# A change to a kernel

A Trainium2 kernel in Tile for eight cores. Each change is traced through the code before it is run; then its result is given, and at the end why.

## The inputs

From the reference program:

~~~python
kernel_name = 'mk_recurrent_d1_jaxref_r4_ec451e'
_drawn_inputs = setup_float32
def setup_float32(seed: int=0):
    np.random.seed(seed)
    _w = jnp.asarray
    def _L0_attn_setup():
        import jax, jax.numpy as jnp
        import numpy as np
        B, S, D = (4, 512, 256)
        key = jax.random.key(0)
        kx, kq, kk, kv = jax.random.split(key, 4)
        bound = float(np.sqrt(6.0 / (D + D)))
        return {'x': jax.random.normal(kx, (B, S, D), dtype=jnp.float32), 'WQ': jax.random.uniform(kq, (D, D), jnp.float32, -bound, bound), 'WK': jax.random.uniform(kk, (D, D), jnp.float32, -bound, bound), 'WV': jax.random.uniform(kv, (D, D), jnp.float32, -bound, bound)}
    _L0_attn_in = _L0_attn_setup()
    def _L0_ffn_setup():
        import jax, jax.numpy as jnp
        import numpy as np
        E = 8
        G = 4
        LG = 2
        TOPK = 2
        ROUTE_SCALE = 1.0
        def _grouped_mm(x, w, counts):
            counts = counts.astype(jnp.int32)
            if hasattr(jax.lax, 'ragged_dot'):
                return jax.lax.ragged_dot(x, w, counts)
            offs = jnp.cumsum(counts)
            eid = jnp.searchsorted(offs, jnp.arange(x.shape[0]), side='right')
            oh = jax.nn.one_hot(eid, w.shape[0], dtype=x.dtype)
            return jnp.einsum('nd,ne,edh->nh', x, oh, w)
        key = jax.random.key(0)
        ks = jax.random.split(key, 8)
        bs, slen, dim, hid, shid = (2, 512, 256, 128, 256)
        std = 0.02
        return {'x': jax.random.normal(ks[0], (bs, slen, dim), jnp.float32), 'w_gate': jax.random.normal(ks[1], (E, dim), jnp.float32) * std, 'w1': jax.random.normal(ks[2], (E, dim, hid), jnp.float32) * std, 'w2': jax.random.normal(ks[3], (E, hid, dim), jnp.float32) * std, 'w3': jax.random.normal(ks[4], (E, dim, hid), jnp.float32) * std, 'sw1': jax.random.normal(ks[5], (shid, dim), jnp.float32) * std, 'sw2': jax.random.normal(ks[6], (dim, shid), jnp.float32) * std, 'sw3': jax.random.normal(ks[7], (shid, dim), jnp.float32) * std, 'expert_bias': jnp.zeros((E,), jnp.float32)}
    _L0_ffn_in = _L0_ffn_setup()
    _d = {'L0_attn_x': _L0_attn_in['x'], 'L0_attn_WQ': _L0_attn_in['WQ'], 'L0_attn_WK': _L0_attn_in['WK'], 'L0_attn_WV': _L0_attn_in['WV'], 'L0_ffn_w_gate': _L0_ffn_in['w_gate'], 'L0_ffn_w1': _L0_ffn_in['w1'], 'L0_ffn_w2': _L0_ffn_in['w2'], 'L0_ffn_w3': _L0_ffn_in['w3'], 'L0_ffn_sw1': _L0_ffn_in['sw1'], 'L0_ffn_sw2': _L0_ffn_in['sw2'], 'L0_ffn_sw3': _L0_ffn_in['sw3'], 'L0_ffn_expert_bias': _L0_ffn_in['expert_bias']}
    _x0 = _d['L0_attn_x']
    _d['L0_attn_x'] = jax.random.normal(jax.random.fold_in(jax.random.key(0), 1), (8, 512, 256), dtype=_x0.dtype)
    del _x0
    return _d
def setup_float32(seed=0):
    import zlib
    import numpy as np
    out = dict(_drawn_inputs(seed))
    spreads = {'L0_ffn_expert_bias': (0.0, 0.8)}
    factors = {'L0_attn_WQ': 8.0,
     'L0_attn_WK': 8.0,
     'L0_attn_WV': 8.0,
     'L0_ffn_w_gate': 8.0,
     'L0_ffn_w1': 8.0,
     'L0_ffn_w2': 8.0,
     'L0_ffn_w3': 8.0,
     'L0_ffn_sw1': 8.0,
     'L0_ffn_sw2': 8.0,
     'L0_ffn_sw3': 8.0}
    for name, (base, spread) in spreads.items():
        noise = np.random.default_rng([zlib.crc32(name.encode()), seed]).standard_normal(out[name].shape)
        drawn = base * np.exp(spread * noise) if base else spread * noise
        out[name] = jnp.asarray(drawn.astype(out[name].dtype))
    for name, factor in factors.items():
        out[name] = (out[name] * factor).astype(out[name].dtype)
    return out
def setup_inputs():
    return {k: jnp.asarray(v).astype(jnp.bfloat16) for k, v in setup_float32(0).items()}
~~~

## The kernel

This version passes the check below. Lines that stand in the diff are not repeated here, as marked.

~~~python
# ... lines 1 to 3 stand in the diff
    get_dma_mask_from_physical,
    logical_to_physical_core_id,
)
from concourse.masks import make_causal_mask, make_identity
BF = mybir.dt.bfloat16
F32 = mybir.dt.float32
AF = mybir.ActivationFunctionType
OP = mybir.AluOpType
AX = mybir.AxisListType
ET = mybir.EngineType
# ... lines 14 to 19 stand in the diff
    return bass.AP(ap.tensor, ap.offset + off, [list(ap.ap[0])] + [list(d) for d in dims])
def kernel(tc, ins, outs):
    nc = tc.nc
# ... lines 23 to 38 stand in the diff
            return sm.tile([128, 512], F32, name="sm_t")
        xt = [T(f"xt{i}", [128, 2, 256]) for i in range(2)]
        xr = x[0].rearrange("(h t p) d -> h p t d", h=2, p=128)
# ... lines 42 to 48 stand in the diff
            t = T(name, [128, 2, 256])
            dma.dma_start(out=t[:], in_=ins[key].rearrange("(k p) n -> p k n", p=128))
            return t
        WQ = wload("WQ", "L0_attn_WQ")
        WK = wload("WK", "L0_attn_WK")
        sw1 = wload("sw1", "L0_ffn_sw1")
        sw3 = wload("sw3", "L0_ffn_sw3")
        WV = wload("WV", "L0_attn_WV")
        sw2 = wload("sw2", "L0_ffn_sw2")
        w1 = T("w1", [128, 8, 2, 128])
        dma.dma_start(out=w1[:], in_=ins["L0_ffn_w1"].rearrange("g (p k) h -> p g k h", k=2))
        w3 = T("w3", [128, 8, 2, 128])
        dma.dma_start(out=w3[:], in_=ins["L0_ffn_w3"].rearrange("g (p k) h -> p g k h", k=2))
        w2 = T("w2", [128, 8, 256])
# ... lines 63 to 132 stand in the diff
                    pe.transpose(pxt[:, k * 512 + t * 128:k * 512 + (t + 1) * 128],
# ... lines 134 to 193 stand in the diff
        ve = T("ve", [128, 4, 8, 7])
        dve.tensor_tensor(out=ve[:], in0=view(wea, 0, [[105, 4], [7, 8], [1, 7]]),
                          in1=view(wea, 13, [[105, 4], [7, 8], [6, 7]]), op=OP.subtract)
        re = T("re", [128, 4, 8], F32)
        dve.tensor_reduce(out=re[:], in_=ve[:], axis=AX.X, op=OP.add)
# ... lines 199 to 224 stand in the diff
            for (W, D) in ((WQ, QT), (WK, KT)):
                p = pmm()
                for k in range(2):
                    pe.matmul(p[:], lhsT=W[:, k, m * 128:(m + 1) * 128], rhs=xnT[:, k, :], start=(k == 0), stop=(k == 1))
# ... lines 229 to 235 stand in the diff
            for t in (2 * h, 2 * h + 1):
                for k in range(2):
# ... lines 238 to 259 stand in the diff
                pe.matmul(p[:, 0:n], lhsT=QT[:, m, t * 128:(t + 1) * 128], rhs=KT[:, m, 0:n], start=(m == 0), stop=False)
# ... lines 261 to 295 stand in the diff
                pe.matmul(pB[:, 8 * g:8 * g + 8], lhsT=w3[:, g, k, :], rhs=x8[:, k, :], start=(k == 0), stop=(k == 1))
# ... lines 297 to 315 stand in the diff
            for j in range(4):
# ... lines 317 to 322 stand in the diff
        H = T("H", [128, 64])
        dve.tensor_tensor(out=H[:], in0=pC[:, 0:64], in1=B[:], op=OP.mult)
# ... lines 325 to 363 stand in the diff
~~~

## The check

Each version is built for the chip and then run in the instruction-level simulator with its race detector on. The run must end, and the outputs must be finite and agree with the reference within bounds. A version can fail by a data race, a semaphore race, a deadlock, NaN or inf, wrong values, a read of memory that it has not written, or a refusal by the build. The simulator fills memory that was never written with NaN and refuses most reads of bytes that still belong to an earlier tile. Tile gives a tile its slot at its first write; tiles of one tag take their slots in the order in which the code first writes them, while other ready work may be reordered; a deadlock over slots is found when the kernel is built.

## Change 1, to the kernel above

~~~diff
--- before.py
+++ after.py
@@ -1,3 +1,4 @@
+from contextlib import ExitStack
 from concourse import bass, mybir
 from concourse.libnrt import (
     PhysicalAddress,
@@ -14,6 +15,7 @@
 GROUPS = [list(range(8))]
 BIG = 1e30
 PADV = -3e38
+ORDER = (1, 2, 3, 0)
 def input_shard_spec():
     return {"L0_attn_x": (("core_a", "core_b", "hbm"), None, None)}
 def view(ap, off, dims):
@@ -23,16 +25,16 @@
     x = ins["L0_attn_x"]
     out = outs[0]
     dma, act, dve, pe, pool = nc.sync, nc.scalar, nc.vector, nc.tensor, nc.gpsimd
-    from contextlib import ExitStack
     with ExitStack() as es:
         sb = es.enter_context(tc.sbuf_pool(name="sb", bufs=1))
         tp = es.enter_context(tc.psum_pool(name="tp", bufs=2))
         mm = es.enter_context(tc.psum_pool(name="mm", bufs=4))
         sm = es.enter_context(tc.psum_pool(name="sm", bufs=2))
+        es.enter_context(tc.manual_schedule(engines={ET.PE, ET.Activation, ET.DVE, ET.Pool}))
         def T(name, shape, dt=BF):
             return sb.tile(shape, dt, name=name)
-        def ptp(dt=BF, cols=1024):
-            return tp.tile([128, cols], dt, name="tp_t")
+        def ptp():
+            return tp.tile([128, 1024], BF, name="tp_t")
         def pmm():
             return mm.tile([128, 512], F32, name="mm_t")
         def psm():
@@ -42,7 +44,7 @@
         dma.dma_start(out=xt[0][:], in_=xr[0])
         act.dma_start(out=xt[1][:], in_=xr[1])
         wg = T("wg", [8, 256])
-        dma.dma_start(out=wg[:], in_=ins["L0_ffn_w_gate"][:, :])
+        pool.dma_start(out=wg[:], in_=ins["L0_ffn_w_gate"][:, :])
         bias = T("bias", [128, 8])
         act.dma_start(out=bias[:], in_=ins["L0_ffn_expert_bias"][:].partition_broadcast(128))
         def wload(name, key):
@@ -63,70 +65,58 @@
         dma.dma_start(out=w2[:], in_=ins["L0_ffn_w2"].rearrange("g h d -> h g d"))
         def xtile(t):
             return xt[t // 2][:, t % 2, :]
+        ones = T("ones", [128, 512])
+        dve.memset(ones[:], 1.0)
         ident = T("ident", [128, 128])
         make_identity(nc, ident[:])
-        cmean = T("cmean", [128, 128])
-        pool.memset(cmean[:], 1.0 / 256)
-        ones = T("ones", [128, 1])
-        pool.memset(ones[:], 1.0)
-        ones8 = T("ones8", [8, 128], F32)
-        pool.memset(ones8[:], 1.0)
-        gp = T("gp", [128, 4, 7], F32)
-        pool.memset(gp[:], PADV)
+        warm = pmm()
+        for _ in range(6):
+            pe.matmul(warm[:], lhsT=ones[:, 0:128], rhs=ones[:], start=True, stop=True)
+        gp = T("gp", [128, 4, 10], F32)
+        dve.memset(gp[:], PADV)
+        Lg = T("Lg", [128, 4, 4, 7])
+        dve.memset(Lg[:], -1.5)
         mp = T("mp", [128, 4, 15], F32)
-        pool.memset(mp[:], PADV)
-        Wg = T("Wg", [128, 4, 21])
-        pool.memset(Wg[:], 1.0)
+        dve.memset(mp[:], PADV)
         We = T("We", [128, 4, 105])
-        pool.memset(We[:], 1.0)
+        dve.memset(We[:], 1.0)
         kk = T("kk", [128, 2, 8], F32)
-        pool.memset(kk[:, 0, :], -7.0)
-        pool.memset(kk[:, 1, :], -6.0)
+        dve.memset(kk[:, 0, :], -7.0)
+        dve.memset(kk[:, 1, :], -6.0)
+        geb = T("geb", [128, 8, 9])
+        dve.memset(geb[:], 1.0)
+        sel8 = T("sel8", [64, 8])
+        zero64 = T("zero64", [64, 8], F32)
+        dve.memset(zero64[:], 0.0)
+        Z = T("Z", [128, 2, 120])
+        dve.memset(Z[:], 0.0)
+        with nc.allow_low_precision("0/1 selection"):
+            dve.tensor_reduce(out=sel8[:], in_=ident[0:64, 0:64].rearrange("p (r e) -> p e r", e=8), axis=AX.X, op=OP.add)
+        TRI = T("TRI", [64, 8], F32)
+        dve.tensor_tensor_scan(out=TRI[:], data0=sel8[:], data1=zero64[:], initial=0.0, op0=OP.add, op1=OP.add)
+        pos = T("pos", [128, 8], F32)
+        pool.iota(pos[:], pattern=[[256, 4], [1, 2]], base=0, channel_multiplier=2, allow_small_or_imprecise_dtypes=True)
+        soff = T("soff", [8, 8], F32)
+        pool.iota(soff[:], pattern=[[-128, 8]], base=0, channel_multiplier=0, allow_small_or_imprecise_dtypes=True)
+        pool.affine_select(out=soff[:], in_=soff[:], compare_op=OP.is_le, fill=0.0, base=0, pattern=[[0, 8]],
+                           channel_multiplier=1)
         cmask = T("cmask", [128, 128])
         make_causal_mask(nc, cmask[:], mask_val=-BIG)
-        pos = T("pos", [128, 8], F32)
-        pool.iota(pos[:], pattern=[[256, 4], [1, 2]], base=0, channel_multiplier=2,
-                  allow_small_or_imprecise_dtypes=True)
-        soff = T("soff", [1, 8, 8], F32)
-        pool.iota(soff[:], pattern=[[-128, 8], [0, 8]], base=0, channel_multiplier=0,
-                  allow_small_or_imprecise_dtypes=True)
-        Z = T("Z", [128, 2, 120])
-        pool.memset(Z[:], 0.0)
-        Rsend = T("Rsend", [8, 8, 256])
-        pool.memset(Rsend[:], 0.0)
-        geb = T("geb", [128, 8, 9])
-        pool.memset(geb[:], 1.0)
-        zero1 = T("zero1", [1, 8], F32)
-        pool.memset(zero1[:], 0.0)
-        sel = T("sel", [64, 128])
-        pool.memset(sel[:], 0.0)
-        with nc.allow_low_precision("0/1 selection"):
-            dve.tensor_reduce(out=sel[:, 0:8], in_=ident[0:64, 0:64].rearrange("p (r e) -> p e r", e=8),
-                              axis=AX.X, op=OP.add)
+        Rall = T("Rall", [64, 256])
+        pool.memset(Rall[:], 0.0)
         a8 = T("a8", [8, 8, 256])
-        recv = T("recv", [8, 8], F32)
-        Rall = T("Rall", [64, 256])
+        recv = T("recv", [64, 1], F32)
         ev = [T(f"ev{q}", [128, 8, 256]) for q in range(4)]
         cc = es.enter_context(
             tc.collective(replica_groups=GROUPS, shared_outs=[a8[:], recv[:], Rall[:]] + [e[:] for e in ev], sems=7)
         )
-        wgT = ptp()
-        for k in range(2):
-            pe.transpose(wgT[:, k * 8:k * 8 + 8], wg[:, k * 128:(k + 1) * 128], ident[0:8, 0:8])
-        wgs = T("wgs", [128, 2, 8])
-        dve.tensor_copy(wgs[:], wgT[:, 0:16].rearrange("p (k e) -> p k e", k=2))
-        wm = psm()
-        for k in range(2):
-            pe.matmul(wm[:, 0:8], lhsT=cmean[:], rhs=wgs[:, k, :], start=(k == 0), stop=(k == 1))
-        wgc = T("wgc", [128, 2, 8], F32)
-        dve.tensor_tensor(out=wgc[:], in0=wgs[:], in1=wm[:, 0:8].unsqueeze(1).to_broadcast([128, 2, 8]), op=OP.subtract)
-        whi = T("whi", [128, 2, 8])
-        dve.tensor_copy(whi[:], wgc[:])
-        wlo = T("wlo", [128, 2, 8])
-        dve.tensor_tensor(out=wlo[:], in0=wgc[:], in1=whi[:], op=OP.subtract)
         xT = T("xT", [128, 2, 512])
         pxt = ptp()
         lg = psm()
+        st = T("st", [128, 4, 6], F32)
+        mv = T("mv", [128, 4, 2], F32)
+        wgT = ptp()
+        wgs = T("wgs", [128, 2, 8])
         for h in range(2):
             for t in (2 * h, 2 * h + 1):
                 for k in range(2):
@@ -134,60 +124,81 @@
                                  xtile(t)[:, k * 128:(k + 1) * 128], ident[:])
             act.copy(xT[:, :, h * 256:(h + 1) * 256],
                      pxt[:].rearrange("p (k s) -> p k s", k=2)[:, :, h * 256:(h + 1) * 256])
-            for t in (2 * h, 2 * h + 1):
-                n = 0
-                for w in (whi, wlo):
-                    for k in range(2):
-                        pe.matmul(lg[:, t * 8:t * 8 + 8], lhsT=xT[:, k, t * 128:(t + 1) * 128], rhs=w[:, k, :],
-                                  start=(n == 0), stop=(n == 3))
-                        n += 1
-        st = T("st", [128, 4, 6], F32)
-        mv = T("mv", [128, 4, 2], F32)
+            if h == 0:
+                for k in range(2):
+                    pe.transpose(wgT[:, k * 8:k * 8 + 8], wg[:, k * 128:(k + 1) * 128], ident[0:8, 0:8])
+        dve.bn_stats(out=st[:, 0, :], in_=xtile(0))
+        dve.bn_stats(out=st[:, 1, :], in_=xtile(1))
+        dve.tensor_copy(wgs[:], wgT[:, 0:16].rearrange("p (k e) -> p k e", k=2))
+        dve.bn_stats(out=st[:, 2, :], in_=xtile(2))
+        dve.bn_aggr(out=mv[:, 0, :], in_=st[:, 0, :])
+        dve.bn_stats(out=st[:, 3, :], in_=xtile(3))
+        dve.bn_aggr(out=mv[:, 1, :], in_=st[:, 1, :])
+        dve.bn_aggr(out=mv[:, 2, :], in_=st[:, 2, :])
+        dve.bn_aggr(out=mv[:, 3, :], in_=st[:, 3, :])
+        for k in range(2):
+            pe.matmul(lg[:, 64:72], lhsT=ones[:, 0:128], rhs=wgs[:, k, :], start=(k == 0), stop=(k == 1))
+        for t in range(4):
+            for k in range(2):
+                pe.matmul(lg[:, t * 8:t * 8 + 8], lhsT=xT[:, k, t * 128:(t + 1) * 128], rhs=wgs[:, k, :],
+                          start=(k == 0), stop=(k == 1))
         rstd = T("rstd", [128, 4], F32)
+        nmr = T("nmr", [128, 4], F32)
         xn = T("xn", [128, 4, 256])
+        pool.tensor_scalar(out=rstd[:], in0=mv[:, :, 1], scalar1=1e-5, scalar2=-0.5, op0=OP.add, op1=OP.pow)
+        def bc8(ap4):
+            return ap4.unsqueeze(2).to_broadcast([128, 4, 8])
+        lg3 = lg[:, 0:32].rearrange("p (t e) -> p t e", t=4)
+        tm = T("tm", [128, 4, 8], F32)
+        dve.tensor_tensor(out=tm[:], in0=view(lg[:], 64, [[0, 4], [1, 8]]), in1=bc8(mv[:, :, 0]), op=OP.mult)
+        d1 = T("d1", [128, 4, 8], F32)
+        dve.tensor_tensor(out=d1[:], in0=lg3, in1=tm[:], op=OP.subtract)
+        mx = T("mx", [128, 4], F32)
+        dve.tensor_reduce(out=mx[:], in_=d1[:], axis=AX.X, op=OP.max)
+        dve.scalar_tensor_tensor(out=nmr[:], in0=mv[:, :, 0], scalar=-1.0, in1=rstd[:], op0=OP.mult, op1=OP.mult)
+        d2 = T("d2", [128, 4, 8], F32)
         for t in range(4):
-            dve.bn_stats(out=st[:, t, :], in_=xtile(t))
-            dve.bn_aggr(out=mv[:, t, :], in_=st[:, t, :])
-        lnv = T("lnv", [128, 4], F32)
-        eps = T("eps", [128, 1], F32)
-        pool.memset(eps[:], 1e-5)
-        act.activation(out=lnv[:], in_=mv[:, :, 1], func=AF.Ln, bias=eps[:])
-        act.activation(out=rstd[:], in_=lnv[:], func=AF.Exp, scale=-0.5)
+            dve.tensor_scalar(out=d2[:, t, :], in0=d1[:, t, :], scalar1=mx[:, t:t + 1], scalar2=rstd[:, t:t + 1],
+                              op0=OP.subtract, op1=OP.mult)
+        ex = T("ex", [128, 4, 8], F32)
+        act.activation(out=ex[:], in_=d2[:], func=AF.Exp)
+        pxn = ptp()
+        xnT = T("xnT", [128, 2, 512])
+        def xn_transpose(t):
+            for k in range(2):
+                pe.transpose(pxn[:, k * 512 + t * 128:k * 512 + (t + 1) * 128],
+                             xn[:, t, k * 128:(k + 1) * 128], ident[:])
+        pool.tensor_scalar(out=xn[:, 3, :], in0=xtile(3), scalar1=mv[:, 3, 0:1], scalar2=rstd[:, 3:4],
+                           op0=OP.subtract, op1=OP.mult)
+        dve.tensor_scalar(out=xn[:, 0, :], in0=xtile(0), scalar1=mv[:, 0, 0:1], scalar2=rstd[:, 0:1],
+                          op0=OP.subtract, op1=OP.mult)
+        for t in (1, 2):
+            act.activation(out=xn[:, t, :], in_=xtile(t), func=AF.Identity, scale=rstd[:, t:t + 1], bias=nmr[:, t:t + 1])
         for t in range(4):
-            eng = dve if t < 2 else pool
-            eng.tensor_scalar(out=xn[:, t, :], in0=xtile(t), scalar1=mv[:, t, 0:1], scalar2=rstd[:, t:t + 1],
-                              op0=OP.subtract, op1=OP.mult)
+            xn_transpose(t)
+        for h in range(2):
+            act.copy(xnT[:, :, h * 256:(h + 1) * 256],
+                     pxn[:].rearrange("p (k s) -> p k s", k=2)[:, :, h * 256:(h + 1) * 256])
         inc = cc.remote_dma_broadcast_einops(a8[:], xn[0:8, 0, :], remote_sem=cc.sems[0], repeat="R p f -> S p R f")
         cc.wait_inc(cc.sems[0], inc, acquire=[a8[:]])
-        lg3 = lg[:, 0:32].rearrange("p (t e) -> p t e", t=4)
-        mx = T("mx", [128, 4], F32)
-        dve.tensor_reduce(out=mx[:], in_=lg3, axis=AX.X, op=OP.max)
-        d1 = T("d1", [128, 4, 8], F32)
-        dve.tensor_tensor(out=d1[:], in0=lg3, in1=mx[:].unsqueeze(2).to_broadcast([128, 4, 8]), op=OP.subtract)
-        dve.tensor_tensor(out=d1[:], in0=d1[:], in1=rstd[:].unsqueeze(2).to_broadcast([128, 4, 8]), op=OP.mult)
-        ex = T("ex", [128, 4, 8], F32)
-        act.activation(out=ex[:], in_=d1[:], func=AF.Exp)
         smx = T("smx", [128, 4], F32)
         dve.tensor_reduce(out=smx[:], in_=ex[:], axis=AX.X, op=OP.add)
         dve.reciprocal(smx[:], smx[:])
-        sc = T("sc", [128, 4, 8], F32)
-        dve.tensor_tensor(out=sc[:], in0=ex[:], in1=smx[:].unsqueeze(2).to_broadcast([128, 4, 8]), op=OP.mult)
         ss = T("ss", [128, 4, 8], F32)
-        dve.tensor_tensor(out=ss[:], in0=sc[:], in1=bias[:].unsqueeze(1).to_broadcast([128, 4, 8]), op=OP.add)
-        gpa, wga, mpa, wea = gp[:], Wg[:], mp[:], We[:]
+        for t in range(4):
+            dve.scalar_tensor_tensor(out=ss[:, t, :], in0=ex[:, t, :], scalar=smx[:, t:t + 1], in1=bias[:],
+                                     op0=OP.mult, op1=OP.add)
+        gpa, lga, mpa, wea = gp[:], Lg[:], mp[:], We[:]
         dve.tensor_tensor(out=gp[:, :, 3:7], in0=view(ss[:], 0, [[8, 4], [2, 4]]),
                           in1=view(ss[:], 1, [[8, 4], [2, 4]]), op=OP.add)
-        dve.tensor_tensor(out=view(wga, 0, [[21, 4], [3, 4], [1, 3]]),
-                          in0=view(gpa, 0, [[7, 4], [1, 4], [1, 3]]),
-                          in1=view(gpa, 3, [[7, 4], [1, 4], [0, 3]]), op=OP.is_ge)
-        vg = T("vg", [128, 4, 4, 3])
-        dve.tensor_tensor(out=vg[:], in0=view(wga, 0, [[21, 4], [3, 4], [1, 3]]),
-                          in1=view(wga, 5, [[21, 4], [3, 4], [2, 3]]), op=OP.subtract)
+        dve.tensor_tensor(out=Lg[:, :, :, 0:3], in0=view(gpa, 0, [[10, 4], [1, 4], [1, 3]]),
+                          in1=view(gpa, 3, [[10, 4], [1, 4], [0, 3]]), op=OP.is_ge)
+        dve.tensor_tensor(out=Lg[:, :, :, 3:6], in0=view(gpa, 4, [[10, 4], [1, 4], [1, 3]]),
+                          in1=view(gpa, 3, [[10, 4], [1, 4], [0, 3]]), op=OP.is_gt)
         rg = T("rg", [128, 4, 4], F32)
-        dve.tensor_reduce(out=rg[:], in_=vg[:], axis=AX.X, op=OP.add)
-        dve.tensor_scalar(out=rg[:], in0=rg[:], scalar1=-1.5, scalar2=-BIG, op0=OP.is_ge, op1=OP.mult)
-        dve.tensor_tensor(out=view(mpa, 7, [[15, 4], [2, 4], [1, 2]]), in0=view(ss[:], 0, [[8, 4], [2, 4], [1, 2]]),
-                          in1=view(rg[:], 0, [[4, 4], [1, 4], [0, 2]]), op=OP.add)
+        dve.tensor_reduce(out=rg[:], in_=Lg[:], axis=AX.X, op=OP.add)
+        dve.scalar_tensor_tensor(out=view(mpa, 7, [[15, 4], [2, 4], [1, 2]]), in0=view(rg[:], 0, [[4, 4], [1, 4], [0, 2]]),
+                                 scalar=-BIG, in1=view(ss[:], 0, [[8, 4], [2, 4], [1, 2]]), op0=OP.mult, op1=OP.min)
         dve.tensor_tensor(out=view(wea, 0, [[105, 4], [7, 8], [1, 7]]),
                           in0=view(mpa, 0, [[15, 4], [1, 8], [1, 7]]),
                           in1=view(mpa, 7, [[15, 4], [1, 8], [0, 7]]), op=OP.is_ge)
@@ -199,26 +210,16 @@
         E = T("E", [128, 4, 2, 8])
         dve.tensor_tensor(out=E[:], in0=view(re[:], 0, [[8, 4], [0, 2], [1, 8]]),
                           in1=view(kk[:], 0, [[0, 4], [8, 2], [1, 8]]), op=OP.is_equal)
-        cnt = psm()
-        pe.matmul(cnt[0:1, 0:64], lhsT=ones[:], rhs=E[:].rearrange("p t k e -> p (t k e)"), start=True, stop=True)
-        c8 = T("c8", [1, 8], F32)
-        dve.tensor_reduce(out=c8[:], in_=cnt[0:1, 0:64].rearrange("p (j e) -> p e j", e=8), axis=AX.X, op=OP.add)
-        cum = T("cum", [1, 8], F32)
-        dve.tensor_tensor_scan(out=cum[:], data0=c8[:], data1=zero1[:], initial=0.0, op0=OP.add, op1=OP.add)
-        csend = T("csend", [1, 8, 8], F32)
-        dve.tensor_tensor(out=csend[:], in0=soff[:], in1=cum[:].unsqueeze(1).to_broadcast([1, 8, 8]), op=OP.add)
-        inc = cc.remote_dma_broadcast_einops(recv[:], csend[:], remote_sem=cc.sems[1], rearrange="R p S f -> S (R p) f")
-        cc.wait_inc(cc.sems[1], inc, acquire=[recv[:]])
-        EW = T("EW", [128, 4, 2, 8])
-        dve.tensor_tensor(out=EW[:], in0=E[:], in1=view(sc[:], 0, [[8, 4], [0, 2], [1, 8]]), op=OP.mult)
-        pxn = ptp()
-        xnT = T("xnT", [128, 2, 512])
-        for t in range(4):
-            for k in range(2):
-                pe.transpose(pxn[:, k * 512 + t * 128:k * 512 + (t + 1) * 128],
-                             xn[:, t, k * 128:(k + 1) * 128], ident[:])
-        for k in range(2):
-            act.copy(xnT[:, k, :], pxn[:, k * 512:(k + 1) * 512])
+        swT = []
+        for i, w in enumerate((sw1, sw3, sw2)):
+            p = ptp()
+            for a in range(2):
+                for k in range(2):
+                    pe.transpose(p[:, k * 256 + a * 128:k * 256 + (a + 1) * 128], w[:, a, k * 128:(k + 1) * 128], ident[:])
+            d = T(f"swT{i}", [128, 2, 256])
+            act.copy(d[:], p[:, 0:512].rearrange("p (k n) -> p k n", k=2))
+            swT.append(d)
+        sw1T, sw3T, sw2T = swT
         QT = T("QT", [128, 2, 512])
         KT = T("KT", [128, 2, 512])
         for m in range(2):
@@ -229,7 +230,33 @@
                 if D is QT:
                     act.mul(D[:, m, :], p[:], 1.0 / 16)
                 else:
-                    dve.tensor_copy(D[:, m, :], p[:])
+                    act.copy(D[:, m, :], p[:])
+        cnt = psm()
+        for j in range(8):
+            pe.matmul(cnt[0:8, 0:1], lhsT=E[:, j // 2, j % 2, :], rhs=ones[:, 0:1], start=(j == 0), stop=(j == 7))
+        csend = T("csend", [8, 8], F32)
+        dve.tensor_tensor(out=csend[:], in0=soff[:], in1=cnt[0:8, 0:1].to_broadcast([8, 8]), op=OP.add)
+        inc = cc.remote_dma_broadcast_einops(recv[:], csend[:].unsqueeze(2), remote_sem=cc.sems[1],
+                                             rearrange="R p S f -> S (R p) f")
+        cc.wait_inc(cc.sems[1], inc, acquire=[recv[:]])
+        sc = T("sc", [128, 4, 8], F32)
+        dve.tensor_tensor(out=sc[:], in0=ex[:], in1=bc8(smx[:]), op=OP.mult)
+        EW = T("EW", [128, 4, 2, 8])
+        dve.tensor_tensor(out=EW[:], in0=E[:], in1=view(sc[:], 0, [[8, 4], [0, 2], [1, 8]]), op=OP.mult)
+        p8 = ptp()
+        for k in range(2):
+            pe.transpose(p8[:, k * 8:k * 8 + 8], a8[:, 0, k::2], ident[0:8, 0:8])
+        x8 = T("x8", [128, 2, 8])
+        p8v = p8[:, 0:16].rearrange("p (k e) -> p k e", k=2)
+        dve.tensor_copy(Z[:, :, 56:64], p8v)
+        dve.tensor_copy(x8[:], p8v)
+        pA = psm()
+        for g in range(8):
+            for k in range(2):
+                pe.matmul(pA[0:64, 0:128], lhsT=Z[:, k, 56 - 8 * g:120 - 8 * g], rhs=w1[:, g, k, :],
+                          start=(g == 0 and k == 0), stop=(g == 7 and k == 1))
+        A = T("A", [64, 128])
+        dve.tensor_copy(A[:], pA[0:64, 0:128])
         V = T("V", [128, 4, 256])
         for h in range(2):
             p = pmm()
@@ -238,22 +265,11 @@
                     pe.matmul(p[:, (t % 2) * 256:(t % 2 + 1) * 256], lhsT=xnT[:, k, t * 128:(t + 1) * 128],
                               rhs=WV[:, k, :], start=(k == 0), stop=(k == 1))
             dve.tensor_copy(V[:, 2 * h:2 * h + 2, :], p[:].rearrange("p (t d) -> p t d", t=2))
-        swT = []
-        for i, w in enumerate((sw1, sw3, sw2)):
-            p = ptp()
-            for a in range(2):
-                for k in range(2):
-                    pe.transpose(p[:, k * 256 + a * 128:k * 256 + (a + 1) * 128], w[:, a, k * 128:(k + 1) * 128], ident[:])
-            d = T(f"swT{i}", [128, 2, 256])
-            dve.tensor_copy(d[:], p[:, 0:512].rearrange("p (k n) -> p k n", k=2))
-            swT.append(d)
-        sw1T, sw3T, sw2T = swT
-        ORDER = (1, 2, 3, 0)
         P = T("P", [128, 4, 512])
         PT = T("PT", [128, 4, 512])
         nmx = T("nmx", [128, 4], F32)
         rsum = T("rsum", [128, 4], F32)
-        for t in ORDER:
+        def scores(t):
             n = (t + 1) * 128
             p = pmm()
             for m in range(2):
@@ -261,35 +277,15 @@
             pe.matmul(p[:, t * 128:n], lhsT=ident[:], rhs=cmask[:], start=False, stop=True)
             dve.tensor_reduce(out=nmx[:, t:t + 1], in_=p[:, 0:n], axis=AX.X, op=OP.max, negate=True)
             act.activation(out=P[:, t, 0:n], in_=p[:, 0:n], func=AF.Exp, bias=nmx[:, t:t + 1], accum_out=rsum[:, t:t + 1])
-            dve.reciprocal(rsum[:, t:t + 1], rsum[:, t:t + 1])
+        def ptrans(t):
+            n = (t + 1) * 128
             pt = ptp()
             for j in range(t + 1):
                 pe.transpose(pt[:, j * 128:(j + 1) * 128], P[:, t, j * 128:(j + 1) * 128], ident[:])
             dve.tensor_copy(PT[:, t, 0:n], pt[:, 0:n])
-        hT = T("hT", [128, 2, 512])
-        s1 = T("s1", [128, 2, 512])
-        for m in range(2):
-            p1 = pmm()
-            p3 = pmm()
-            for (W, p) in ((sw1T, p1), (sw3T, p3)):
-                for k in range(2):
-                    pe.matmul(p[:], lhsT=W[:, k, m * 128:(m + 1) * 128], rhs=xnT[:, k, :], start=(k == 0), stop=(k == 1))
-            act.activation(out=s1[:, m, :], in_=p1[:], func=AF.Silu)
-            dve.tensor_tensor(out=hT[:, m, :], in0=s1[:, m, :], in1=p3[:], op=OP.mult)
-        p8 = ptp()
-        for k in range(2):
-            pe.transpose(p8[:, k * 8:k * 8 + 8], a8[:, 0, k::2], ident[0:8, 0:8])
-        x8 = T("x8", [128, 2, 8])
-        p8v = p8[:, 0:16].rearrange("p (k e) -> p k e", k=2)
-        dve.tensor_copy(x8[:], p8v)
-        dve.tensor_copy(Z[:, :, 56:64], p8v)
-        pA = psm()
-        for g in range(8):
-            for k in range(2):
-                pe.matmul(pA[0:64, 0:128], lhsT=Z[:, k, 56 - 8 * g:120 - 8 * g], rhs=w1[:, g, k, :],
-                          start=(g == 0 and k == 0), stop=(g == 7 and k == 1))
-        A = T("A", [64, 128])
-        dve.tensor_copy(A[:], pA[0:64, 0:128])
+            dve.reciprocal(rsum[:, t:t + 1], rsum[:, t:t + 1])
+        for t in ORDER:
+            scores(t)
         pB = psm()
         for g in range(8):
             for k in range(2):
@@ -297,19 +293,24 @@
         B = T("B", [128, 64], F32)
         dve.tensor_copy(B[:], pB[:, 0:64])
         thr = psm()
-        pe.matmul(thr[:, 0:8], lhsT=ones8[:], rhs=recv[:], start=True, stop=True)
+        pe.matmul(thr[:, 0:8], lhsT=recv[:].to_broadcast([64, 128]), rhs=TRI[:], start=True, stop=True)
         dve.tensor_tensor(out=geb[:, :, 1:9], in0=view(thr[:], 0, [[0, 8], [1, 8]]),
                           in1=view(pos[:], 0, [[1, 8], [0, 8]]), op=OP.is_le)
         G = T("G", [128, 8, 8])
         dve.tensor_tensor(out=G[:], in0=geb[:, :, 0:8], in1=geb[:, :, 1:9], op=OP.subtract)
         OHW = T("OHW", [128, 8, 64])
-        dve.tensor_tensor(out=view(OHW[:], 0, [[64, 8], [8, 8], [1, 8]]), in0=view(G[:], 0, [[8, 8], [1, 8], [0, 8]]),
-                          in1=view(EW[:], 0, [[8, 8], [0, 8], [1, 8]]), op=OP.mult)
+        for h in range(2):
+            dve.tensor_tensor(out=view(OHW[:], h * 256, [[64, 4], [8, 8], [1, 8]]),
+                              in0=view(G[:], h * 32, [[8, 4], [1, 8], [0, 8]]),
+                              in1=view(EW[:], h * 32, [[8, 4], [0, 8], [1, 8]]), op=OP.mult)
+        OT = T("OT", [64, 1024])
         po = ptp()
-        for j in range(8):
-            pe.transpose(po[0:64, j * 128:(j + 1) * 128], OHW[:, j, :], ident[:])
-        OT = T("OT", [64, 1024])
-        dve.tensor_copy(OT[:], po[0:64, :])
+        for h in range(2):
+            for j in range(4 * h, 4 * h + 4):
+                pe.transpose(po[0:64, j * 128:(j + 1) * 128], OHW[:, j, :], ident[:])
+            dve.tensor_copy(OT[:, h * 512:(h + 1) * 512], po[0:64, h * 512:(h + 1) * 512])
+        for t in ORDER[:2]:
+            ptrans(t)
         S = T("S", [128, 8, 128])
         for h in range(2):
             p = pmm()
@@ -317,6 +318,19 @@
                 pe.matmul(p[:, j * 128:(j + 1) * 128], lhsT=OT[:, (4 * h + j) * 128:(4 * h + j + 1) * 128], rhs=A[:],
                           start=True, stop=True)
             act.activation(out=S[:, 4 * h:4 * h + 4, :], in_=p[:].rearrange("p (j n) -> p j n", j=4), func=AF.Silu)
+        for t in ORDER[2:]:
+            ptrans(t)
+        hT = T("hT", [128, 2, 512])
+        s1 = T("s1", [128, 2, 512])
+        def shared(m):
+            p1 = pmm()
+            p3 = pmm()
+            for (W, p) in ((sw1T, p1), (sw3T, p3)):
+                for k in range(2):
+                    pe.matmul(p[:], lhsT=W[:, k, m * 128:(m + 1) * 128], rhs=xnT[:, k, :], start=(k == 0), stop=(k == 1))
+            act.activation(out=s1[:, m, :], in_=p1[:], func=AF.Silu)
+            dve.tensor_tensor(out=hT[:, m, :], in0=s1[:, m, :], in1=p3[:], op=OP.mult)
+        shared(0)
         pC = psm()
         for j in range(8):
             pe.matmul(pC[:, 0:64], lhsT=S[:, j, :], rhs=OHW[:, j, :], start=(j == 0), stop=(j == 7))
@@ -325,39 +339,55 @@
         pR = psm()
         for g in range(8):
             pe.matmul(pR[0:8, 0:256], lhsT=H[:, 8 * g:8 * g + 8], rhs=w2[:, g, :], start=(g == 0), stop=(g == 7))
-        dve.tensor_copy(Rsend[:, 0, :], pR[0:8, 0:256])
+        Rs = T("Rs", [8, 256])
+        dve.tensor_copy(Rs[:], pR[0:8, 0:256])
+        shared(1)
+        def arms(engines):
+            for arm in tc.SwitchCoreId(engines, n=256):
+                rank = arm.logical % 8
+                phys = [logical_to_physical_core_id(arm.logical - rank + r, arm.node_id_4, trn_type="TRN2")
+                        for r in range(8)]
+                pa0 = PhysicalAddress.from_phys(phys[0])
+                masks = [get_dma_mask_from_physical(p, phys[0]) for p in phys]
+                yield rank, dict(pid=pa0.pnc, routing_id=pa0.rid, dma_engine_mask=masks[rank]), \
+                    [m.bit_count() for m in masks]
+        for rank, to0, incs in arms([ET.Pool]):
+            cc.remote_dma(Rall[8 * rank:8 * rank + 8, :], Rs[:], remote_sem=cc.sems[2], **to0)
+            if rank == 0:
+                cc.wait_inc(cc.sems[2], sum(incs), acquire=[Rall[:]])
         gt = T("gt", [128, 4, 256])
         yt = [T(f"y{t}", [128, 256]) for t in range(4)]
         tmp = T("tmp", [128, 4, 256])
-        for qi, t in enumerate(ORDER):
-            if t == 0:
-                inc = cc.remote_dma_broadcast_einops(Rall[:], Rsend[:], remote_sem=cc.sems[2],
-                                                     rearrange="R p S f -> S (R p) f")
-                cc.wait_inc(cc.sems[2], inc, acquire=[Rall[:]])
+        for t in ORDER:
             po = pmm()
             for j in range(t + 1):
                 pe.matmul(po[:, 0:256], lhsT=PT[:, t, j * 128:(j + 1) * 128], rhs=V[:, j, :], start=(j == 0), stop=(j == t))
             ps = pmm()
             for m in range(2):
-                pe.matmul(ps[:, 0:256], lhsT=hT[:, m, t * 128:(t + 1) * 128], rhs=sw2T[:, m, :], start=(m == 0),
-                          stop=(m == 1 and t != 0))
-            if t == 0:
-                pe.matmul(ps[:, 0:256], lhsT=sel[:], rhs=Rall[:], start=False, stop=True)
+                pe.matmul(ps[:, 0:256], lhsT=hT[:, m, t * 128:(t + 1) * 128], rhs=sw2T[:, m, :], start=(m == 0), stop=(m == 1))
             act.activation(out=gt[:, t, :], in_=ps[:, 0:256], func=AF.Silu)
             dve.scalar_tensor_tensor(out=tmp[:, t, :], in0=po[:, 0:256], scalar=rsum[:, t:t + 1], in1=gt[:, t, :],
                                      op0=OP.mult, op1=OP.mult)
             dve.tensor_tensor(out=yt[t][:], in0=tmp[:, t, :], in1=xtile(t), op=OP.add)
-            for arm in tc.SwitchCoreId([ET.Pool, ET.SP], n=256):
-                rank = arm.logical % 8
-                phys = [logical_to_physical_core_id(arm.logical - rank + r, arm.node_id_4, trn_type="TRN2")
-                        for r in range(8)]
-                masks = [get_dma_mask_from_physical(p, phys[0]) for p in phys]
+            for rank, to0, incs in arms([ET.Pool, ET.SP]):
                 if rank == 0:
-                    dma.dma_start(out=out[0, t * 128:(t + 1) * 128, :], in_=yt[t][:])
-                    cc.wait_inc(cc.sems[3 + t], sum(m.bit_count() for m in masks[1:]), acquire=[ev[t][:]])
+                    r0 = 8 if t == 0 else 0
+                    dma.dma_start(out=out[0, t * 128 + r0:(t + 1) * 128, :], in_=yt[t][r0:128, :])
+                    cc.wait_inc(cc.sems[3 + t], sum(incs[1:]), acquire=[ev[t][:]])
                     dma.dma_start(out=out[1:8, t * 128:(t + 1) * 128, :].rearrange("b p d -> p b d"),
                                   in_=ev[t][:, 1:8, :])
                 else:
-                    pa0 = PhysicalAddress.from_phys(phys[0])
-                    cc.remote_dma(ev[t][:, rank, :], yt[t][:], remote_sem=cc.sems[3 + t], pid=pa0.pnc,
-                                  routing_id=pa0.rid, dma_engine_mask=masks[rank])
+                    cc.remote_dma(ev[t][:, rank, :], yt[t][:], remote_sem=cc.sems[3 + t], **to0)
+        p8o = pmm()
+        for m in range(2):
+            pe.matmul(p8o[0:8, 0:256], lhsT=hT[:, m, 0:8], rhs=sw2T[:, m, :], start=(m == 0), stop=False)
+        pe.matmul(p8o[0:8, 0:256], lhsT=sel8[:], rhs=Rall[:], start=False, stop=True)
+        g8 = T("g8", [8, 256])
+        act.activation(out=g8[:], in_=p8o[0:8, 0:256], func=AF.Silu)
+        t8 = T("t8", [8, 256], F32)
+        dve.scalar_tensor_tensor(out=t8[:], in0=po[0:8, 0:256], scalar=rsum[0:8, 0:1], in1=g8[:], op0=OP.mult, op1=OP.mult)
+        y8 = T("y8", [8, 256])
+        dve.tensor_tensor(out=y8[:], in0=t8[:], in1=xt[0][0:8, 0, :], op=OP.add)
+        for rank, to0, incs in arms([ET.SP]):
+            if rank == 0:
+                dma.dma_start(out=out[0, 0:8, :], in_=y8[:])
~~~

### Trace

1. Hunks in diff order.
- Import moves; `ORDER` becomes global.
- `tc.manual_schedule` covers PE, Activation, DVE and Pool; `ptp` loses its arguments.
- `wg` loads on the Pool queue.
- Constants move to DVE. New ones are `sel8`, `TRI`, `Z`, `Lg`, `soff` [8,8], `Rall` zeroed, `recv` [64,1] and an unread `warm`.
- Gate logits: raw `wgs`, with a column sum at `lg[:, 64:72]`; `rstd` comes from Pool.
- Group ranking uses `Lg`; counts use `cnt[0:8, 0:1]`.
- `swT`, `p8`, `pA` and V move earlier; `scores` and `ptrans` split.
- `Rs` goes to rank 0 alone by `cc.remote_dma` on `sems[2]`.
- Rows 0 to 7 of t=0 are redone through `p8o` and `y8`.

2. Do the gate logits stay the same? The old form subtracted the weight mean and split the result into `whi` and `wlo`. Now `lg[:, t*8:t*8+8]` is x·w, and `lg[:, 64:72]` is the sum of w over 256 rows, from `ones[:, 0:128]` and k=0,1. `tm` is mean times that sum, so `d1` is (x − mean)·w. The operands are bf16 inputs and transposes do not round them, so no split is needed. `tm` and `d1` each take one PSUM operand. Five groups share `lg`'s bank, but each ends before the next `start`, and `first_mm` clears bits rather than data. No sum is lost.

3. Softmax and normalisation: `rstd` is (var + 1e-5)^-0.5 on Pool, with SBUF operands. `d2` is (d1 − mx)·rstd, and rstd is positive, so the maximum commutes with it. `nmr` is −mean·rstd, and ACT Identity computes x·rstd + nmr for t=1,2. DVE does t=0 and Pool t=3, so all four `xn` rows have a writer before `xn_transpose`. In `ss`, ex·smx + bias equals the old sum.

4. Does the group choice survive? `gp` is 10 wide, pads at 0..2 and 7..9. For group g the first compare reads g..g+2 (earlier groups) with `is_ge`; the second reads g+4..g+6 (later ones) with `is_gt`. Group 0 meets three pads, then groups 1..3. Group 3 meets groups 0..2, then pads. PADV never wins. Slot 6 stays −1.5, so `rg` is beaten − 1.5: −1.5 or −0.5 for chosen groups, 0.5 or 1.5 for others. Times −1e30 and `min` with ss gives ss for chosen groups and at most −0.5e30 otherwise. That is top two of four.

5. Is the `scalar_tensor_tensor` form with three free dimensions legal? Out is [[15,4],[2,4],[1,2]], in0 [[4,4],[1,4],[0,2]], in1 [[8,4],[2,4],[1,2]]. Each folds on its own to at most two free dimensions: [15,4][1,8]; [1,16][0,2]; [1,32]. The Trainium skill does not give this instruction's pattern rank, so a small build risk remains.

6. Counts and thresholds. `cnt` sums `E[:, j // 2, j % 2, :]` over eight j into partitions 0..7. `soff` is −128·S; `affine_select` with `is_le` on p keeps p=0 and fills 0 elsewhere. Thus `csend[e, S]` is cnt[e], less 128·S at e=0. The rearrangement `"R p S f -> S (R p) f"` with p=8, f=1 fills `recv` at 8R+e, all 64 rows.
`sel8[p, e]` is 1 when p%8 equals e, and the scan makes `TRI[p, e]` 1 when p%8 ≤ e. `thr[:, e]` is then the sum over ranks and e'≤e of counts, less 8·128·S = 1024·S. The old kernel formed the same number. Both matmul operands are F32, and the DVE operation forming `csend` reads one PSUM operand.

7. Could manual order deadlock over slots? Tag `tp_t` (2): pxt, wgT, pxn, three sw, p8, po, four pt. pxn needs pxt's `act.copy`, issued on ACT before `ex`; p8 needs the second sw copy, which precedes QT on ACT. The first pt takes p8's slot, freed by `Z` and `x8`. The second takes po's, freed by `OT`.
Tag `sm_t` (2): lg, cnt, pA, pB, thr, pC, pR. pB needs `csend`; thr needs the `A` copy; pC needs `B`; pR needs `geb`. Each of these comes earlier on DVE than anything depending on the new tile.
Tag `mm_t` (4): warm, four QK, two V, four scores, two S, p1/p3 twice, then eight po/ps and p8o. The third score tile waits for a QK or V copy already issued. At the end t=0's `po`, its `ps` and `p8o` are three live tiles in four slots, so `t8` can still read `po[0:8]`.

8. Cross-engine cycles: PE waits for `a8` at p8 and `recv` at thr. Pool sends a8 after `xn[:, 0]`, and csend after `cnt`, which precedes p8 on PE. On DVE, `csend` precedes `Z`. ACT's QT and KT copies need nothing from the collectives. Each rank sends before it waits, so no cycle closes.

9. Does `sems[2]` meet its target? Every rank, rank 0 included, sends `Rs` once with `masks[rank]`; rank 0 waits for `sum(incs)` over all eight. For `ev` rank 0 does not send, and `sum(incs[1:])` omits it. No other increment uses `sems[2]`. Rows `8 * rank` to `8 * rank + 8` are disjoint.

10. `Rall` is zeroed on Pool before the collective opens and is listed in `shared_outs`. Could a remote write beat rank 0's memset? A remote `Rs` depends on rank 0's a8, whose `xn` needs `rstd`, a later Pool instruction. Completion rather than issue matters, and `xn` waits for `rstd` to complete; the collective's handling of `shared_outs` comes on top of this, and its lines are not printed. Ranks 1..7 receive no remote data and PE reads their zeros. On rank 0 the arm's `acquire=[Rall[:]]` precedes PE's read.

11. Output rows: for t=0 rank 0 stores `yt[0][8:128]`; rows 0..7 come from `y8`. `p8o` adds shared rows 0..7 (start at m=0), then `sel8`·Rall closes with stop. `rsum[0:8, 0:1]` was inverted in `ptrans(0)`, after its accumulating Exp. The two stores are disjoint. Other ranks formerly added zeros, so dropping that leaves their rows unchanged.

12. Early buffers: `geb` column 0 stays 1.0 and columns 1..8 are written; both OHW halves cover j=0..7, and S reads OT after both copies. P's unwritten columns past n are not read. `warm` is written and never read, which harms nothing. PT, rsum and V have writers before the final loop.

13. Weighing: no trace reached a wrong index, unmatched count or slot cycle. The riskiest new access is PE's read of `Rall` after an arm in which only rank 0 waits; `cc.wait_inc(cc.sems[2], sum(incs), acquire=[Rall[:]])`, with the earlier zeroing, closes it. Remaining doubt lies in unseen collective handling and the folded pattern. The forecast is a pass.

Verdict before the run: it passes the check (chance of passing: 80 in 100).

### Result

The version was refused by the build.

~~~text
AssertionError: affine_select: compare_op=is_le must be one of is_gt, is_ge, is_equal, not_equal, the comparisons TENSOR_SCALAR_AFFINE_SELECT encodes (neuron-cc: NCC_IXCG808 "Unimplemented ALU opcode"); for < / <= negate base, channel_multiplier and the pattern steps and use is_gt / is_ge
~~~

## Trying a fix

The message rejects `compare_op=is_le` in an `affine_select`: the instruction encodes only is_gt, is_ge, is_equal and not_equal. The one printed call is `pool.affine_select(out=soff[:], in_=soff[:], compare_op=OP.is_le, ...)`, which the change added for the new [8, 8] `soff`. With base 0, pattern step 0 and `channel_multiplier=1`, its tested value is p, and p <= 0 keeps the iota's -128·S only on partition 0 and fills 0.0 on partitions 1 to 7. The intent is sound, but the opcode cannot be encoded. A repair can supply the same selection in an allowed comparison. Negating the multiplier gives -p >= 0, which is true for p = 0 alone. The other printed `OP.is_le` is in a `tensor_tensor`, which the message does not concern.

~~~diff
--- before.py
+++ after.py
@@ -99,6 +99,6 @@
         soff = T("soff", [8, 8], F32)
         pool.iota(soff[:], pattern=[[-128, 8]], base=0, channel_multiplier=0, allow_small_or_imprecise_dtypes=True)
-        pool.affine_select(out=soff[:], in_=soff[:], compare_op=OP.is_le, fill=0.0, base=0, pattern=[[0, 8]],
-                           channel_multiplier=1)
+        pool.affine_select(out=soff[:], in_=soff[:], compare_op=OP.is_ge, fill=0.0, base=0, pattern=[[0, 8]],
+                           channel_multiplier=-1)
         cmask = T("cmask", [128, 128])
         make_causal_mask(nc, cmask[:], mask_val=-BIG)
~~~

The comparison is now one of the four allowed, and -p >= 0 selects the same partition, so `csend` and the thresholds keep their intended values. The patch adds no tile, wait or count. The build stopped early, so new forms are still untested: the scan, the broadcast `recv` weights, the three-dimensional `scalar_tensor_tensor`, the manual order and the transfer to rank 0. None shows a fault in the code, which makes a pass likelier than not. Chance of passing: 73 in 100.

The patched version was refused by the build.

~~~text
AssertionError: tensor_scalar on nc.gpsimd: op0=add and op1=pow must each be one of bypass, add, subtract, mult, max, min, is_equal, is_gt, is_ge, is_le, is_lt, the Pool engine's TENSOR_SCALAR op set (neuron-cc: NCC_IXCG966 "Instruction engine check failed (Pool)"; a bit-vector op pair is a Vector-engine-only form there, NCC_IBIR766). not_equal and the bit-vector ops run on nc.vector.tensor_scalar; divide, pow, mod and abs_max on neither engine's tensor_scalar
~~~

### A second try, on top of the first

The first fault is gone; another that it hid now shows. The message refuses `tensor_scalar` on `nc.gpsimd` with op0=add and op1=pow, because `pow` is outside the Pool engine's listed operations, and it adds that neither engine's `tensor_scalar` takes `pow`. The line is `pool.tensor_scalar(out=rstd[:], in0=mv[:, :, 1], scalar1=1e-5, scalar2=-0.5, ...)`, with which the change replaced the Ln and Exp pair. A move to DVE would therefore fail too. The repair must supply (var + 1e-5)^-0.5 in encodable operations. The replaced form does: exp(-0.5 · ln(var + eps)) on ACT. It must precede `nmr`, `d2` and `xn` in the manual order, so it stands where the refused line stood. The other printed Pool `tensor_scalar` uses subtract and mult, both allowed.

~~~diff
--- before.py
+++ after.py
@@ -146,5 +146,9 @@
         nmr = T("nmr", [128, 4], F32)
         xn = T("xn", [128, 4, 256])
-        pool.tensor_scalar(out=rstd[:], in0=mv[:, :, 1], scalar1=1e-5, scalar2=-0.5, op0=OP.add, op1=OP.pow)
+        lnv = T("lnv", [128, 4], F32)
+        eps = T("eps", [128, 1], F32)
+        pool.memset(eps[:], 1e-5)
+        act.activation(out=lnv[:], in_=mv[:, :, 1], func=AF.Ln, bias=eps[:])
+        act.activation(out=rstd[:], in_=lnv[:], func=AF.Exp, scale=-0.5)
         def bc8(ap4):
             return ap4.unsqueeze(2).to_broadcast([128, 4, 8])
~~~

Both activations are the forms that the passing kernel used, and they give the same `rstd`. On ACT they follow the two `xT` copies and precede `ex`; they wait only for `mv` and `eps`, neither of which needs a later ACT instruction, so no cycle closes. The new tiles add 20 bytes of data per partition. The build has twice revealed a hidden refusal, and the broadcast `recv` operand, the scan and the remote transfer remain untested, so doubt stays. Chance of passing: 66 in 100.

The patched version passed the check.

The pass confirms that both refusals are gone; the patched version was not run on a chip. The patch cures both faults, and gives up the one-instruction `rstd` on Pool for two ACT instructions. `is_equal` with `channel_multiplier=1` would also select p = 0. The first try's list of untested forms left out the printed `op1=OP.pow`, where the second fault stood. "twice revealed a hidden refusal" overcounts: only the second refusal was hidden.

## Why change 1 failed

The rules come from the build's own messages: an operand of the right kind may still be outside the set that one instruction encodes. Before the change, the printed kernel code had no direct `affine_select`: `soff` was an iota on a single partition and needed no selection.

The second fault follows the same kind of rule. A power is in neither engine's `tensor_scalar`, so changing the engine alone cannot mend it. Before the change, ACT's logarithm and exponential formed `rstd`, and the first refusal hid the new form.

On a chip. The build refuses this version, so no program exists and nothing reaches a chip.

The trace in hindsight. Step 6 went wrong. It wrote that "`affine_select` with `is_le` on p keeps p=0 and fills 0 elsewhere", which is right about the values, and moved on. It never asked whether the operand was legal. The printed call could raise the question, but the answer needs the builder's rule.

Step 3 made the same slip. It wrote that `rstd` is "(var + 1e-5)^-0.5 on Pool, with SBUF operands", checking the formula and the memory but not whether the engine has the operation.

The doubt about the folded `scalar_tensor_tensor` pattern, raised in step 5 and again in step 13, did not come true: the check accepted that form.

Step 1 has two slips that do not matter to the result. It lists `Z` among the new constants, but the kernel before the change already had `Z`, filled on Pool, and the change only moves its memset to DVE. It also says that V moves earlier, but V still follows the QK products, and `swT`, `p8` and `pA`, which came after it, now come before it.

To carry over. When a change adds an `affine_select` or a `tensor_scalar`, or moves one to another engine, check each operation against the set that the instruction encodes on that engine, as well as working out the values: `affine_select` takes is_gt, is_ge, is_equal or not_equal, and `pow` is in neither engine's `tensor_scalar`.
